# A change to a kernel

A Trainium2 kernel in raw Bass. Each change is traced through the code before it is run; then its result is given, and at the end why.

## The inputs

From the reference program:

~~~python
kernel_name = 'mk_vit_tower_postln_d1_tok_img256_r4_67c5bc'
~~~

The reference program's inputs, by name, type and shape:

~~~text
x: float32 [64, 64, 64, 64]
L0_tok_ln_q_w: float32 [64]
L0_tok_ln_q_b: float32 [64]
L0_tok_Wq: float32 [64, 64]
L0_tok_ln_kv_w: float32 [64]
L0_tok_ln_kv_b: float32 [64]
L0_tok_Wkv: float32 [128, 64]
L0_tok_proj_w: float32 [64, 64]
L0_tok_proj_b: float32 [64]
L0_attn_a: float32 [64]
L0_attn_W_B: float32 [64, 64]
L0_attn_b_B: float32 [64]
L0_attn_W_C: float32 [64, 64]
L0_attn_b_C: float32 [64]
L0_attn_W_D: float32 [64, 64]
L0_attn_b_D: float32 [64]
L0_ffn_sW1: float32 [64, 64]
L0_ffn_sb1: float32 [64]
L0_ffn_sW2: float32 [64, 128]
L0_ffn_sb2: float32 [128]
L0_ffn_sW3: float32 [128, 64]
L0_ffn_sb3: float32 [64]
L0_ffn_eW1: float32 [4, 64, 128]
L0_ffn_eb1: float32 [4, 128]
L0_ffn_eW2: float32 [4, 128, 64]
L0_ffn_eb2: float32 [4, 64]
L0_ffn_eW3: float32 [4, 64, 64]
L0_ffn_eb3: float32 [4, 64]
L0_ffn_gW: float32 [64, 4]
L0_ffn_gb: float32 [4]
~~~

## The kernel

This version passes the check below. Parts that the changes do not touch are left out, as marked.

~~~python
from contextlib import ExitStack
import numpy as np
import concourse.bass as bass
from concourse import mybir
ALU = mybir.AluOpType
ACT = mybir.ActivationFunctionType
AX = mybir.AxisListType
F32 = mybir.dt.float32
P = 128
B, C, H, W = 64, 64, 64, 64
S = 4
N_PIX = S * S
HEADS = 8
D = C // HEADS
HW = (H // S) * (W // S)
PAIRS = B // 2
UNITS = PAIRS
PX = H * W // 2
PT = HW // 2
CH = 512
NJ = PX // CH
E = 4
NF = 4
DT = 1.0 / HW
L = 16
NCK = HW // L
EPS = 1e-5
ITERS = PAIRS // 2
G = 2 * HW // P
K_ONES, K_CEN, K_EYE, K_IND, K_AVG, K_PATCH, K_UP, K_EPS, K_END = 0, 128, 256, 384, 448, 512, 576, 592, 593
V_LNQW, V_LNQB, V_LNKW, V_LNKB, V_PROJB, V_A, V_BB, V_BC, V_BD, N_VEC = range(10)
T_RAW, T_PROJ, T_VEC, T_END = 0, 384, 512, 512 + N_VEC
R_SSM, R_EW1, R_SW1, R_SW2, R_SW3, R_EW2, R_EW3, R_GW, R_B3, R_GB, R_EB, R_END = (
# ... lines 34 to 42 stand in the diff
    k[:, K_ONES:K_CEN] = blocks
    k[:, K_CEN:K_EYE] = np.eye(P) - blocks
    k[:, K_EYE:K_IND] = np.eye(P)
    for b in range(2):
        for p in range(P):
            k[p, K_IND + 32 * b + 16 * b + p // D] = 1.0
            at = K_AVG + 32 * b + 16 * b + HEADS * (p // C)
            k[p, at:at + HEADS] = 1.0 / C
    for p in range(P):
        for b in range(2):
            k[p, K_PATCH + 32 * b + 16 * b + (p % W) // S] = 1.0
    for e in range(E):
        for f in range(E):
            k[:, K_UP + E * e + f] = float(f >= e)
    k[:, K_EPS] = EPS
    return k
def build(nc, t):
    ctx = ExitStack()
    with ctx:
        def sb(name, *shape):
            return ctx.enter_context(nc.sbuf_tensor("sb_" + name, list(shape), F32))
        def sem(name):
            return ctx.enter_context(nc.semaphore(name))
        banks = [ctx.enter_context(nc.psum_tensor(f"bank{i}", [P, CH], F32)) for i in range(8)]
        arena = sb("arena", P, NF * 2 * PX)
        hT = sb("hT", P, PAIRS * HW)
# ... lines 69 to 71 left out
        prodv = sb("prodv", P, 8, CH)
# ... lines 73 to 79 left out
        vstat = sb("vstat", P, CH)
        rstd = sb("rstd", P, CH)
        score = sb("score", P, CH)
        wgt = sb("wgt", P, CH)
# ... lines 84 to 88 left out
        wT = sb("wT", P, 2, CH)
# ... lines 90 to 97 left out
        sv = sb("sv", P, N_SV)
        cz = sb("cz", P, L + 1, 2)
        cv = sb("cv", P, L + 1, 2)
# ... lines 101 to 105 left out
        wssm = rest_w[:, R_SSM:R_EW1].rearrange("p (a n) -> p a n", a=3)
# ... lines 107 to 128 left out
        x = arena[:, :].rearrange("p (m b n) -> p m b n", m=NF, b=2)
# ... lines 130 to 158 left out
        rstd_ready = sem("rstd_ready")
        bias_term_mm = sem("bias_term_mm")
        bias_term_ready = sem("bias_term_ready")
        keys_mm = sem("keys_mm")
        keys_times_q = sem("keys_times_q")
        scores_mm = sem("scores_mm")
        scores_scaled = sem("scores_scaled")
        scores_biased = sem("scores_biased")
        score_max_ready = sem("score_max_ready")
        score_max_spread = sem("score_max_spread")
        scores_shifted = sem("scores_shifted")
        scores_exp = sem("scores_exp")
        exp_summed = sem("exp_summed")
        sum_inverted = sem("sum_inverted")
        inverse_sum_ready = sem("inverse_sum_ready")
        weights_raw = sem("weights_raw")
        weights_ready = sem("weights_ready")
        weights_turned = sem("weights_turned")
        weights_copied = sem("weights_copied")
        values_mm = sem("values_mm")
        values_weighted = sem("values_weighted")
        aggregate_mm = sem("aggregate_mm")
        aggregate_copied = sem("aggregate_copied")
        aggregate_turned = sem("aggregate_turned")
        aggregate_ready = sem("aggregate_ready")
        projected_mm = sem("projected_mm")
# ... lines 185 to 193 stand in the diff
        residual_ready = sem("residual_ready")
        centred_mm = sem("centred_mm")
        centred_squared = sem("centred_squared")
        norm_variance_mm = sem("norm_variance_mm")
        norm_log_ready = sem("norm_log_ready")
        norm_rstd_ready = sem("norm_rstd_ready")
        normed_ready = sem("normed_ready")
        logits_mm = sem("logits_mm")
        logits_biased = sem("logits_biased")
        logits_max = sem("logits_max")
        logits_shifted = sem("logits_shifted")
        logits_exp = sem("logits_exp")
        logits_sum = sem("logits_sum")
        logits_inverse = sem("logits_inverse")
        gates_ready = sem("gates_ready")
        gates_compared = sem("gates_compared")
        ties_found = sem("ties_found")
        ties_counted = sem("ties_counted")
        wins_ready = sem("wins_ready")
        rank_ready = sem("rank_ready")
        gate_max = sem("gate_max")
        gates_shifted = sem("gates_shifted")
        gates_exp = sem("gates_exp")
        picked = sem("picked")
        picked_sum = sem("picked_sum")
# ... lines 219 to 239 left out
        def count(value):
            return max(value, 0) if isinstance(value, int) else value
        def pipeline(eng, step, total):
# ... lines 243 to 245 left out
            with eng.Fori(1, (total - tail) // NF) as k:
# ... lines 247 to 250 left out
        ring = banks[0:3]
        bank_s, bank_sq, bank_mu, bank_ag, bank_t = banks[3:8]
        RING_K, RING_P, RING_V = 1, 9, 10
        mix = arena[:, :]
        pos = [0]
        def cut(n):
            a = mix[:, pos[0]:pos[0] + n]
            pos[0] += n
            return a
        h2 = cut(2 * CH).rearrange("p (i n) -> p i n", i=2)
        sq3 = cut(CH)
        ln3 = cut(CH)
        h1s = cut(CH)
        h1e = cut(8 * CH).rearrange("p (m e n) -> p m e n", m=2, e=E)
        h2s = cut(2 * CH).rearrange("p (m n) -> p m n", m=2)
        h2e = cut(4 * CH).rearrange("p (m q n) -> p m q n", m=2, q=2)
        eprod = cut(2 * CH).rearrange("p (r n) -> p r n", r=2)
        esum2 = cut(CH).rearrange("p (r m e c) -> p r m e c", r=2, m=2, e=2)
        gsum = cut(CH)
        ysb = cut(CH)
        ycen = cut(CH)
        ysq = cut(CH)
        out_t = cut(2 * CH).rearrange("p (i a n) -> p i a n", i=2, a=2)
        lg = cut(32)
        lgx = cut(32)
        gat = cut(32)
        pick = cut(32)
        wmoe = cut(32)
        l8 = cut(8 * 8).rearrange("p (a n) -> p a n", a=8)
        y8 = cut(8 * 4).rearrange("p (a n) -> p a n", a=4)
# ... lines 281 to 298 stand in the diff
        bank_o = banks[6:8]
        def mixture(eng, step):
            for i in range(2):
                step(i, i)
            with eng.Fori(1, ITERS // 2 - 1) as k:
                for p in range(2):
                    step(2 * k + p, p)
            for i in range(ITERS - 2, ITERS):
                step(i, i % 2)
        def fixed(j):
            return min(2 * j + 3, 2 * L)
        block = ctx.enter_context(nc.Block())
        @block.sync
        def _(sp):
            def load(u, m):
                sp.wait_ge(values_mm, count((u - NF) * 8 + 8))
                half = m % 2
                for b in range(2):
                    src = t["x"][(u - half) + b]
                    sp.dma_start(x[:, m, b, :], src[:, half * PX:(half + 1) * PX]).then_inc(x_in[m], 16)
            sp.dma_start(tok_w[:, :], t["tok_w"]).then_inc(tok_in, 16)
            load(0, 0)
            sp.dma_start(const[:, :], t["const"]).then_inc(const_in, 16)
            for u in range(1, NF):
                load(u, u)
            sp.dma_start(rest_w[:, :], t["rest_w"]).then_inc(rest_in, 16)
            with sp.Fori(1, UNITS // NF) as k:
# ... lines 326 to 334 left out
            with sp.Fori(0, ITERS // 2) as k:
# ... lines 336 to 340 left out
        def _(pool):
            def patch_sums(u, m):
# ... lines 343 to 346 left out
                for i in range(2):
                    pool.tensor_tensor(out[i], rows[:, :, 2 * i], rows[:, :, 2 * i + 1], ALU.add).then_inc(row_pairs_added, 1)
                pool.wait_ge(row_pairs_added, 2 * u + 2)
                pool.tensor_tensor(rows2[:, 0, :], rows2[:, 0, :], rows2[:, 1, :], ALU.add).then_inc(rows_added, 1)
# ... lines 351 to 353 left out
                pool.tensor_tensor(two, four[:, :, 0:2], four[:, :, 2:4], ALU.add).then_inc(half_rows_added, 1)
                pool.wait_ge(half_rows_added, u + 1)
                pool.wait_ge(mean_taken, 2 * u)
                pool.tensor_tensor(sum16[:, :], two[:, :, 0], two[:, :, 1], ALU.add).then_inc(patch_summed, 1)
            def softmax(u):
# ... lines 359 to 364 left out
                pool.tensor_tensor(sc, sc, spread(cbias), ALU.add).then_inc(scores_biased, 1)
                pool.wait_ge(score_max_spread, u + 1)
                pool.tensor_tensor(sc, sc, spread(smxs), ALU.subtract).then_inc(scores_shifted, 1)
                pool.wait_ge(scores_exp, u + 1)
                pool.wait_ge(weights_turned, u)
                pool.tensor_tensor(wgt[:, :], score[:, :], rstd[:, :], ALU.mult).then_inc(weights_raw, 1)
                pool.wait_ge(weights_raw, u + 1)
                pool.wait_ge(inverse_sum_ready, u + 1)
                pool.tensor_tensor(wg, wg, spread(srz), ALU.mult).then_inc(weights_ready, 1)
# ... lines 374 to 376 left out
            def step(n, m):
                if not isinstance(n, int) or n + 2 < UNITS:
                    patch_sums(n + 2, (m + 2) % NF)
                if not isinstance(n, int) or n + 1 < UNITS:
                    softmax(n + 1)
            pipeline(pool, step, UNITS)
            def combine(i):
                for g in range(G):
                    pool.wait_ge(experts_weighted, G * i + g + 1)
                    pool.wait_ge(gated_summed, count(G * i + g - 1))
                    pr = eprod[:, g % 2, :].rearrange("p (m e c) -> p m e c", m=2, e=E)
                    half = esum2[:, g % 2]
                    pool.tensor_tensor(half, pr[:, :, 0:2], pr[:, :, 2:4], ALU.add).then_inc(half_summed, 1)
# ... lines 390 to 392 left out
                    pool.tensor_tensor(gsum[:, g * P:(g + 1) * P].rearrange("p (m c) -> p m c", m=2),
                                       half[:, :, 0], half[:, :, 1], ALU.add).then_inc(gated_summed, 1)
            def rows(a):
                return a.rearrange("p (n c) -> p n c", c=C)
            def finish(i, p):
                pool.wait_ge(mean_ready, i + 1)
                pool.tensor_tensor(rows(ycen), rows(ysb), y8[:, 1, :][:, :, None].to_broadcast([P, 8, C]),
                                   ALU.subtract).then_inc(out_centred, 1)
                pool.wait_ge(out_rstd_ready, i + 1)
                pool.wait_ge(stored[p], count((i - p) * (STORE // 2)))
                pool.tensor_tensor(out_t[:, p].rearrange("p a (n c) -> p (a n) c", c=C), rows(ycen),
                                   y8[:, 3, :][:, :, None].to_broadcast([P, 8, C]),
                                   ALU.mult).then_inc(out_ready, 1)
            def mstep(i, p):
                if not isinstance(i, int) or i >= 1:
# ... lines 408 to 412 left out
        def _(act):
            act.preload_act_table_set("natural_log_exp_and_others")
            act.wait_ge(setup_mm, 1)
            act.activation(wqkv[:, :, :].rearrange("p a n -> p (a n)"), banks[0][:, 0:3 * P], ACT.Copy).then_inc(weights_centred, 1)
# ... lines 417 to 420 left out
            def q_rstd(u):
# ... lines 422 to 425 left out
                act.activation(qstat[:, :], qstat[:, :], ACT.Ln, bias=eps).then_inc(q_log_ready, 1)
# ... lines 427 to 429 left out
            def query(u, m):
                act.wait_ge(q_scaled, u + 1)
                act.wait_ge(bias_term_mm, count(u - 1))
                act.wait_ge(keys_times_q, count(8 * u - 8))
                act.activation(qbuf[:, m % 2].rearrange("p b n t -> p (b n) t"),
                               qraw[:, :, None].to_broadcast([P, 2 * PT, S]), ACT.Identity,
                               scale=float(C) ** -0.5, bias=bqkv[:, 0:1]).then_inc(q_ready, 1)
# ... lines 437 to 450 left out
            def pixel_rstd(u):
                act.wait_ge(variance_ready, u + 1)
                act.activation(vstat[:, :], vstat[:, :], ACT.Ln, bias=eps).then_inc(log_ready, 1)
# ... lines 454 to 459 left out
            def copy_w(u, m):
                act.wait_ge(weights_turned, u + 1)
                act.wait_ge(values_weighted, count(8 * u - 8))
# ... lines 463 to 486 left out
            expo(0)
            pixel_mean(1)
            def step(n, m):
                nxt = not isinstance(n, int) or n + 1 < UNITS
                nxt2 = not isinstance(n, int) or n + 2 < UNITS
                prev = not isinstance(n, int) or n >= 1
                if nxt:
                    score_bias(n + 1)
                if prev:
                    copy_agg(n - 1)
                    copy_turned(n - 1)
                if nxt:
                    pixel_rstd(n + 1)
                if nxt2:
                    squares(n + 2, (m + 2) % NF, 0)
                copy_w(n, m)
                if nxt2:
                    squares(n + 2, (m + 2) % NF, 1)
                    take_means(n + 2, (m + 2) % NF)
                    q_rstd(n + 2)
                    query(n + 2, m)
                if nxt:
                    expo(n + 1)
                if nxt2:
                    pixel_mean(n + 2)
            pipeline(act, step, UNITS)
# ... lines 513 to 532 stand in the diff
                act.wait_ge(norm_variance_mm, i)
                act.activation(sq3, bank_cen[:, :], ACT.Square).then_inc(centred_squared, 1)
            def norm_rstd(i):
                act.wait_ge(norm_variance_mm, i + 1)
                act.wait_ge(normed_ready, i)
                act.activation(ln3, bank_var[:, :], ACT.Ln, bias=eps).then_inc(norm_log_ready, 1)
                act.wait_ge(norm_log_ready, i + 1)
                act.activation(ln3, ln3, ACT.Exp, scale=-0.5).then_inc(norm_rstd_ready, 1)
            def relu(i, k):
                act.wait_ge(hidden_mm, 15 * i + k + 1)
                if k == 0:
                    dst, bias = h1s, ebias[:, 6:7]
                elif k < 9:
                    dst, bias = h1e[:, (k - 1) // E, (k - 1) % E], ebias[:, (k - 1) % E:(k - 1) % E + 1]
                elif k < 11:
                    dst, bias = h2s[:, k - 9], ebias[:, 7:8]
                else:
                    dst, bias = h2e[:, (k - 11) // 2, (k - 11) % 2], ebias[:, 4 + (k - 11) % 2:5 + (k - 11) % 2]
                act.activation(dst, ring[k % 3][:, :], ACT.Relu, bias=bias).then_inc(hidden_ready, 1)
            def out_sq(i):
                act.wait_ge(out_centred, i + 1)
                act.wait_ge(out_square_sum, i)
                act.activation(ysq, ycen, ACT.Square).then_inc(out_squared, 1)
            def out_rstd(i):
                act.wait_ge(out_square_sum, i + 1)
                act.activation(y8[:, 2, :], y8[:, 2, :], ACT.Ln, scale=1.0 / C, bias=eps).then_inc(out_log_ready, 1)
# ... lines 559 to 563 left out
            def mstep(i, p):
                nxt = not isinstance(i, int) or i + 1 < ITERS
                prev = not isinstance(i, int) or i >= 1
# ... lines 567 to 595 left out
        def _(pe):
            pe.wait_ge(const_in, 16)
            pe.wait_ge(weights_scaled, 3)
            pe.matmul(banks[0][:, 0:3 * P], centre, scaled[:, :],
                      start=True, stop=True).then_inc(setup_mm, 1)
            pe.matmul(banks[1][:, 0:1], raw[:, 0 * P:1 * P], vec(V_LNQB), start=True, stop=True)
            pe.matmul(banks[1][:, 1:2], raw[:, 1 * P:2 * P], vec(V_LNKB), start=True, stop=True)
            pe.matmul(banks[1][:, 2:3], raw[:, 2 * P:3 * P], vec(V_LNKB), start=True, stop=True).then_inc(setup_mm, 1)
            pe.wait_ge(weights_scaled, 4)
            pe.matmul(banks[2][:, 0:1], projw[:, :], bqkv[:, 2:3], start=True, stop=True).then_inc(setup_mm, 1)
# ... lines 606 to 614 left out
            def head_sums(bank, what, b, src):
                for j in range(NJ):
                    mm = pe.matmul(bank[32 * j:32 * j + 32, :], what, src[:, j * CH:(j + 1) * CH],
# ... lines 618 to 631 left out
            def ring_free(u, idx):
                first = isinstance(u, int) and u <= 1
                last = isinstance(u, int) and u == UNITS - 1
                if idx <= 2:
                    if first:
                        pe.wait_ge(keys_times_q, 8 * u)
                    else:
                        pe.wait_ge(values_weighted, count(8 * (u - 2) + 6 + idx))
                elif idx == 3:
                    pe.wait_ge(bias_term_ready, u + 1)
                elif idx < RING_P:
                    pe.wait_ge(keys_times_q, count(8 * u + idx - 3))
                elif idx == RING_P:
                    if isinstance(u, int) and u >= UNITS - 2:
# ... lines 646 to 648 left out
                elif idx < RING_V + 2:
                    if last:
                        pe.wait_ge(values_weighted, 8 * u)
                    else:
                        pe.wait_ge(keys_times_q, count(8 * (u + 1) + idx - 3))
                elif idx == RING_V + 2:
                    pe.wait_ge(tokens_ready, u)
                else:
                    pe.wait_ge(values_weighted, count(8 * u + idx - RING_V - 2))
# ... lines 658 to 665 left out
            def keys(u, m, c):
                ring_free(u, RING_K + c)
                b, j = c // NJ, c % NJ
                pe.matmul(ring[(RING_K + c) % 3][:, :], wqkv[:, 1, :], x[:, m, b, j * CH:(j + 1) * CH],
# ... lines 670 to 681 left out
            def values(u, m, c):
                ring_free(u, RING_V + c)
                b, j = c // NJ, c % NJ
                for r in range(4):
                    at = j * CH + r * P
                    mm = pe.matmul(ring[(RING_V + c) % 3][:, r * P:(r + 1) * P], x[:, m, b, at:at + P],
# ... lines 688 to 724 left out
            def step(n, m):
                prev = not isinstance(n, int) or n >= 1
                nxt = not isinstance(n, int) or n + 1 < UNITS
                nxt2 = not isinstance(n, int) or n + 2 < UNITS
# ... lines 729 to 736 left out
                    for c in range(2, 5):
                        keys(n + 1, m1, c)
                turn_weights(n)
                if nxt:
                    for c in range(5, 8):
                        keys(n + 1, m1, c)
                if prev:
                    project(n - 1)
                if nxt:
                    scores(n + 1, 0)
                for c in range(8):
                    values(n, m, c)
                    if c == 0 and nxt2:
                        query(n + 2, m2)
                    if c == 1 and nxt:
                        scores(n + 1, 1)
                    if c == 4 and nxt2:
                        pixel_means(n + 2, m2)
                    if c == 5:
                        aggregate(n, 0)
                if nxt2:
                    pixel_squares(n + 2, m2)
                aggregate(n, 1)
            pipeline(pe, step, UNITS)
            turn_aggregate(UNITS - 1)
# ... lines 762 to 785 stand in the diff
                pe.wait_ge(logits_biased, i)
                pe.matmul(bank_var[:, :], ones64, sq3, start=True, stop=True).then_inc(norm_variance_mm, 1)
            def logits(i, p):
                pe.wait_ge(normed_ready, i + 1)
                pe.wait_ge(norm_log_ready, i + 1)
                pe.wait_ge(routing_copied, i)
                for g in range(G):
                    mm = pe.matmul(bank_var[:, 8 * g:8 * g + 8], h2[:, p, tokens_of(g)], gw[:, :],
                                   start=True, stop=True)
                mm.then_inc(logits_mm, 1)
            def ring_use(i, k):
                pe.wait_ge(hidden_ready, count(15 * i + k - 2))
                return ring[k % 3]
            def mstep(i, p):
                nxt = not isinstance(i, int) or i + 1 < ITERS
                if nxt:
                    centre_rows(i + 1)
                pe.matmul(ring_use(i, 0)[:, :], sw1[:, :], h2[:, p, :], start=True, stop=True).then_inc(hidden_mm, 1)
                for k in range(1, 9):
                    pe.matmul(ring_use(i, k)[:, :], ew1[:, (k - 1) // E, (k - 1) % E, :], h2[:, p, :],
                              start=True, stop=True).then_inc(hidden_mm, 1)
                if nxt:
                    variance(i + 1)
                for k in range(9, 11):
                    pe.wait_ge(hidden_ready, 15 * i + 1)
# ... lines 811 to 821 left out
                if nxt:
                    pe.wait_ge(norm_log_ready, i + 2)
                else:
                    pe.wait_ge(logits_biased, i + 1)
                pe.transpose(bank_var[0:32, 0:P], wmoe, eye).then_inc(routing_turned, 1)
                for g in range(G):
                    cols, toks = slice(g * P, (g + 1) * P), tokens_of(g)
                    pe.wait_ge(experts_weighted, count(G * i + g - 1))
                    pe.wait_ge(hidden_ready, 15 * i + 15)
                    for im in range(2):
                        for q in range(2):
                            at = im * 256 + q * P
                            mm = pe.matmul(bank_o[g % 2][:, at:at + P], h2e[:, im, q, toks], ew3[:, q, :],
                                           start=True, stop=True)
                    mm.then_inc(experts_mm, 1)
                    if g == 0:
                        pe.wait_ge(sum_ready, i)
                        pe.wait_ge(routing_copied, i + 1)
                    pe.matmul(bank_base[:, cols], h2[:, p, toks], eye, start=True, stop=False, skip_group_check=True)
                    for im in range(2):
                        pe.matmul(bank_base[:, g * P + C * im:g * P + C * im + C], h2s[:, im, toks], sw3[:, :],
                                  start=False, stop=False, skip_group_check=True)
                    mm = pe.matmul(bank_base[:, cols], wmT[0:33, p, :], b3[0:33, g, :],
                                   start=False, stop=True, skip_group_check=True)
                mm.then_inc(base_done, 1)
# ... lines 847 to 852 stand in the diff
            logits(0, 0)
            mixture(pe, mstep)
        @block.vector
        def _(dve):
            n_coefs = [0]
            def link(ins):
                n_coefs[0] += 1
                ins.then_inc(coefs, 1)
                dve.wait_ge(coefs, n_coefs[0])
            dve.memset(wmT[32:33, :, :], 1.0).then_inc(ones_row, 1)
            dve.wait_ge(tok_in, 16)
            for n, v in ((0, V_LNQW), (1, V_LNKW), (2, V_LNKW)):
                dve.tensor_scalar(scaled[:, n * P:(n + 1) * P], raw[:, n * P:(n + 1) * P], vec(v), None,
                                  ALU.mult).then_inc(weights_scaled, 1)
            def svc(n):
                return sv[:, n:n + 1]
            link(dve.tensor_scalar(svc(SV_A), vec(V_A), DT * DT, None, ALU.mult))
            link(dve.tensor_scalar(svc(SV_S), svc(SV_A), 1.0, None, ALU.add))
            link(dve.reciprocal(svc(SV_S), svc(SV_S)))
            link(dve.scalar_tensor_tensor(svc(SV_NM), svc(SV_A), -1.0, svc(SV_S), ALU.mult, ALU.mult))
            link(dve.tensor_scalar(svc(SV_F), svc(SV_S), DT * DT, None, ALU.mult))
            link(dve.tensor_tensor(svc(SV_FB), svc(SV_F), vec(V_BB), ALU.mult))
            link(dve.tensor_tensor(svc(SV_CD), vec(V_BC), vec(V_BD), ALU.add))
            link(dve.tensor_scalar(svc(SV_NS), svc(SV_S), -1.0, None, ALU.mult))
            link(dve.tensor_scalar(svc(SV_G), svc(SV_S), 1.0, None, ALU.add))
            link(dve.tensor_tensor(svc(SV_G), svc(SV_G), svc(SV_NM), ALU.add))
            for a, n in ((cz, 0), (cz, 1), (cv, 0), (cv, 1)):
                link(dve.memset(a[:, 0, n:n + 1], float((a is cz) == (n == 0))))
            for j in range(L):
                link(dve.tensor_scalar(cacc[:, :], cz[:, j, :], svc(SV_NM), None, ALU.mult))
                link(dve.scalar_tensor_tensor(cv[:, j + 1, :], cv[:, j, :], svc(SV_S), cacc[:, :], ALU.mult, ALU.add))
                link(dve.tensor_tensor(cz[:, j + 1, :], cz[:, j, :], cv[:, j + 1, :], ALU.add))
            assert n_coefs[0] == N_COEFS
            dve.wait_ge(setup_mm, 2)
            dve.tensor_copy(bqkv[:, 1:3], banks[1][:, 1:3]).then_inc(biases_ready, 1)
            dve.tensor_scalar(bqkv[:, 0:1], banks[1][:, 0:1], float(C) ** -0.5, None, ALU.mult).then_inc(biases_ready, 1)
            dve.wait_ge(biases_ready, 2)
            dve.wait_ge(const_in, 16)
            dve.tensor_scalar(indbk[:, :], const[:, K_IND:K_AVG], bqkv[:, 1:2], None, ALU.mult).then_inc(weights_scaled, 1)
            dve.wait_ge(setup_mm, 3)
            dve.tensor_tensor(bqkv[:, 3:4], banks[2][:, 0:1], vec(V_PROJB), ALU.add).then_inc(weights_scaled, 1)
            def query_var(u):
                dve.wait_ge(q_mean_squared, u + 1)
                dve.tensor_tensor(qstat[:, :], bank_sq[:, 2 * PT:4 * PT], qstat[:, :], ALU.subtract).then_inc(q_variance_ready, 1)
            def query_scaled(u):
# ... lines 898 to 900 left out
                dve.tensor_tensor(qraw[:, :], bank_mu[:, 0:2 * PT], qrstd[:, :], ALU.mult).then_inc(q_scaled, 1)
            def pixel_var(u):
                dve.wait_ge(mean_squared, u + 1)
                dve.wait_ge(pixel_square_mm, u + 1)
                dve.tensor_tensor(vstat[:, :], bank_sq[:, :], vstat[:, :], ALU.subtract).then_inc(variance_ready, 1)
            def key_products(u, m, c):
# ... lines 907 to 910 left out
                if j == 0:
                    dve.wait_ge(scores_mm, count(2 * u - 1 + b))
                shape = "p (h s n) -> p h s n"
                q = qbuf[:, m % 2, b, 32 * j:32 * j + 32, :].rearrange("p (h w) t -> p h (w t)", h=2)
                dve.tensor_tensor(prodk[:, b, j * CH:(j + 1) * CH].rearrange(shape, h=2, s=S),
                                  ring[(RING_K + c) % 3][:, :].rearrange(shape, h=2, s=S),
                                  q[:, :, None, :].to_broadcast([P, 2, S, W]),
                                  ALU.mult).then_inc(keys_times_q, 1)
            def score_scale(u):
# ... lines 920 to 922 left out
                dve.tensor_tensor(score[:, :], bank_s[:, :], rstd[:, :], ALU.mult).then_inc(scores_scaled, 1)
# ... lines 924 to 932 left out
            def score_sum(u):
                dve.wait_ge(scores_exp, u + 1)
                dve.tensor_reduce(ssm[:, :].rearrange("p (h w) -> p h w", h=2), by_patch(score), AX.XY,
                                  ALU.add).then_inc(exp_summed, 1)
# ... lines 937 to 943 left out
            def value_products(u, m, c):
# ... lines 945 to 948 left out
                if j == 0:
                    dve.wait_ge(aggregate_mm, count(2 * u - 1 + b))
                k = wT[:, m % 2, :].rearrange("p (r k) -> p r k", r=4)[:, :, 32 * j + 16 * b:32 * j + 16 * b + 16]
                shape = "p (r k d) -> p r k d"
                dve.tensor_tensor(prodv[:, c, :].rearrange(shape, r=4, d=D),
                                  ring[(RING_V + c) % 3][:, :].rearrange(shape, r=4, d=D),
                                  k[:, :, :, None].to_broadcast([P, 4, 16, D]), ALU.mult).then_inc(values_weighted, 1)
            def tokens(u, m):
                dve.wait_ge(projected_mm, u + 1)
                half = m % 2
                pairs = hT[:, :].rearrange("p (g b n) -> p g b n", b=2, n=HW)
                dst = pairs[:, (u - half) // 2, :, half * PT:(half + 1) * PT]
                dve.scalar_tensor_tensor(dst, ring[RING_P % 3][:, 0:2 * PT].rearrange("p (b n) -> p b n", b=2),
                                         bqkv[:, 3:4], means[:, m, 0, :].rearrange("p (b n) -> p b n", b=2),
                                         ALU.add, ALU.add).then_inc(tokens_ready, 1)
# ... lines 964 to 972 left out
            score_sum(0)
            score_inverse(0)
            def step(n, m):
                nxt = not isinstance(n, int) or n + 1 < UNITS
                nxt2 = not isinstance(n, int) or n + 2 < UNITS
                m1 = (m + 1) % NF
                if nxt:
                    pixel_var(n + 1)
                if nxt:
                    for c in range(8):
                        key_products(n + 1, m1, c)
                if not isinstance(n, int) or n >= 1:
                    tokens(n - 1, (m - 1) % NF)
                for c in range(8):
                    value_products(n, m, c)
                    if c == 0 and nxt2:
                        query_var(n + 2)
                    if c == 1 and nxt:
                        score_scale(n + 1)
                    if c == 2 and nxt2:
                        query_scaled(n + 2)
                    if c == 4 and nxt:
                        score_max(n + 1)
                if nxt:
                    score_sum(n + 1)
# ... lines 998 to 1048 stand in the diff
                dve.tensor_tensor(h2[:, p, :], bank_cen[:, :], ln3, ALU.mult).then_inc(normed_ready, 1)
            def by_row(a):
                return a.rearrange("p (n e) -> p n e", e=E)
            def spread(a):
                return a[:, :, None].to_broadcast([P, 8, E])
            def routing(i):
                mx, sm, rc, m1, tot, inv = (l8[:, n, :] for n in range(6))
                dve.wait_ge(logits_mm, i + 1)
                dve.tensor_tensor(by_row(lg), by_row(bank_var[:, 0:32]), gbias[:, None, :].to_broadcast([P, 8, E]),
                                  ALU.add).then_inc(logits_biased, 1)
                dve.wait_ge(logits_biased, i + 1)
                dve.tensor_reduce(mx, by_row(lg), AX.X, ALU.max).then_inc(logits_max, 1)
                dve.wait_ge(logits_max, i + 1)
                dve.tensor_tensor(by_row(lgx), by_row(lg), spread(mx), ALU.subtract).then_inc(logits_shifted, 1)
                dve.wait_ge(logits_exp, i + 1)
                dve.tensor_reduce(sm, by_row(lgx), AX.X, ALU.add).then_inc(logits_sum, 1)
                dve.wait_ge(logits_sum, i + 1)
                dve.reciprocal(rc, sm).then_inc(logits_inverse, 1)
                dve.wait_ge(logits_inverse, i + 1)
                dve.tensor_tensor(by_row(gat), by_row(lgx), spread(rc), ALU.mult).then_inc(gates_ready, 1)
                dve.wait_ge(gates_ready, i + 1)
                dve.tensor_reduce(m1, by_row(gat), AX.X, ALU.max).then_inc(gate_max, 1)
                dve.wait_ge(gate_max, i + 1)
                dve.tensor_tensor(by_row(pick), by_row(gat), spread(m1), ALU.subtract).then_inc(gates_shifted, 1)
                own = by_row(gat)[:, :, :, None].to_broadcast([P, 8, E, E])
                other = by_row(gat)[:, :, None, :].to_broadcast([P, 8, E, E])
# ... lines 1075 to 1080 left out
                dve.tensor_tensor(ti, ti, up, ALU.mult).then_inc(ties_counted, 1)
                dve.wait_ge(ties_counted, i + 1)
                dve.tensor_tensor(beat, beat, tie, ALU.subtract).then_inc(wins_ready, 1)
                dve.wait_ge(wins_ready, i + 1)
                dve.tensor_reduce(by_row(lg), bt, AX.X, ALU.add).then_inc(rank_ready, 1)
                dve.wait_ge(rank_ready, i + 1)
                dve.wait_ge(gates_exp, i + 1)
                dve.scalar_tensor_tensor(pick, lg, 1.5, pick, ALU.is_lt, ALU.mult).then_inc(picked, 1)
                dve.wait_ge(picked, i + 1)
                dve.tensor_reduce(tot, by_row(pick), AX.X, ALU.add).then_inc(picked_sum, 1)
# ... lines 1091 to 1093 left out
                dve.tensor_tensor(by_row(wmoe), by_row(pick), spread(inv), ALU.mult).then_inc(routing_ready, 1)
            def weigh(i, g):
                dve.wait_ge(experts_mm, G * i + g + 1)
                dve.wait_ge(half_summed, count(G * i + g - 1))
                w8 = wmoe[:, 8 * g:8 * g + 8][:, :, None].to_broadcast([P, 8, C])
                dve.tensor_tensor(eprod[:, g % 2, :].rearrange("p (n c) -> p n c", c=C),
                                  bank_o[g % 2][:, :].rearrange("p (n c) -> p n c", c=C), w8,
                                  ALU.mult).then_inc(experts_weighted, 1)
            def rows(a):
                return a.rearrange("p (n c) -> p n c", c=C)
            def total(i):
# ... lines 1105 to 1107 left out
                dve.tensor_tensor(ysb, bank_base[:, :], gsum, ALU.add).then_inc(sum_ready, 1)
                dve.wait_ge(sum_ready, i + 1)
                dve.tensor_reduce(y8[:, 0, :], rows(ysb), AX.X, ALU.add).then_inc(sum_added, 1)
                dve.wait_ge(sum_added, i + 1)
                dve.tensor_scalar(y8[:, 1, :], y8[:, 0, :], 1.0 / C, None, ALU.mult).then_inc(mean_ready, 1)
            def square_sum(i):
                dve.wait_ge(out_squared, i + 1)
                dve.wait_ge(out_rstd_ready, i)
                dve.tensor_reduce(y8[:, 2, :], rows(ysq), AX.X, ALU.add).then_inc(out_square_sum, 1)
            normed(0, 0)
            def mstep(i, p):
                prev = not isinstance(i, int) or i >= 1
# ... lines 1120 to 1124 left out
                if not isinstance(i, int) or i + 1 < ITERS:
# ... lines 1126 to 1131 left out
_OUT = (B, HW, C)
# ... lines 1133 to 1135 left out
def _tokenizer_pack(a):
    out = np.zeros((P, T_END), np.float32)
    wkv = a["L0_tok_Wkv"]
    for n, w in enumerate((a["L0_tok_Wq"], wkv[0:C], wkv[C:2 * C], a["L0_tok_proj_w"])):
        _blocks(out, T_RAW + n * P, w.T)
    for n, name in enumerate(("tok_ln_q_w", "tok_ln_q_b", "tok_ln_kv_w", "tok_ln_kv_b", "tok_proj_b",
# ... lines 1142 to 1145 left out
def _rest_pack(a):
    out = np.zeros((P, R_END), np.float32)
    for n, name in enumerate("BCD"):
# ... lines 1149 to 1151 left out
    for i in range(2):
        r = slice(C * i, C * i + C)
# ... lines 1154 to 1156 left out
        for e in range(E):
            at = R_EW1 + (E * i + e) * P
            out[r, at:at + P] = a["L0_ffn_eW1"][e]
        for q in range(2):
            at = R_EW3 + q * P + C * i
            out[r, at:at + C] = a["L0_ffn_eW3"][2 * q + i]
            out[r, R_EB + 4 + q] = a["L0_ffn_eb2"][2 * q + i]
        for g in range(G):
            at = R_B3 + g * P + C * i
            out[8 * g + E * i:8 * g + E * i + E, at:at + C] = a["L0_ffn_eb3"]
            out[32, at:at + C] = a["L0_ffn_sb3"]
# ... lines 1168 to 1173 left out
def kernel(**inputs):
# ... lines 1175 to 1177 left out
    arrays = {
        "x": np.ascontiguousarray(a["x"]).reshape(PAIRS, P, H * W),
# ... lines 1180 to 1185 left out
    t["out"] = nc.dram_tensor("out", (PAIRS, 2, HW, C), F32, kind="ExternalOutput").ap()
# ... lines 1187 to 1189 left out
~~~

## The check

Each version is built for the chip and then run in the instruction-level simulator with its race detector on. The run must end, and the outputs must be finite and agree with the reference within bounds. A version can fail by a data race, a semaphore race, a deadlock, NaN or inf, wrong values, a read of memory that it has not written, or a refusal by the build. The simulator fills memory that was never written with NaN and refuses most reads of bytes that still belong to an earlier tile.

## Change 1, to the kernel above

~~~diff
--- before.py
+++ after.py
@@ -34,9 +34,11 @@
     0, 384, 1408, 1536, 1792, 1856, 2112, 2368, 2376, 2888, 2892, 2900)
 SV_A, SV_S, SV_NM, SV_F, SV_FB, SV_CD, SV_NS, SV_G, N_SV = range(9)
 N_COEFS = 14 + 3 * L
-N_MIX = 8
+HP = PAIRS * HW // 2
+HS = HP // L
+N_PIECE = HP // CH
 STORE = 4 * 16
-N_RES = L // 2
+N_RES = 4
 def shape_constants():
     k = np.zeros((P, K_END), np.float32)
     blocks = np.kron(np.eye(2), np.ones((C, C))) / C
@@ -185,9 +187,9 @@
         tokens_ready = sem("tokens_ready")
         drive_mm = sem("drive_mm")
         force_ready = sem("force_ready")
-        scan_step = sem("scan_step")
-        carry_step = sem("carry_step")
-        chunk_fixed = sem("chunk_fixed")
+        scan_step = [sem(f"scan_step{h}") for h in range(2)]
+        carry_step = [sem(f"carry_step{h}") for h in range(2)]
+        chunk_fixed = [sem(f"chunk_fixed{h}") for h in range(2)]
         mixed_mm = sem("mixed_mm")
         gelu_ready = sem("gelu_ready")
         silu_ready = sem("silu_ready")
@@ -281,18 +283,20 @@
         beat = cut(P)
         tie = cut(P)
         assert pos[0] <= NF * 2 * PX
-        force = arena[:, 0:PAIRS * HW]
-        z = arena[:, PAIRS * HW:2 * PAIRS * HW]
+        force = arena[:, 0:2 * HP]
+        z = arena[:, 2 * HP:4 * HP]
         vel = xsq[:, 0, 0:CH]
         zin = xsq[:, 0, 2 * CH:3 * CH]
         vin = xsq[:, 0, 3 * CH:4 * CH]
         ctmp = xsq[:, 1, 0:2 * PAIRS]
         def chunk(a, n):
             return a.rearrange("p (n k) -> p n k", k=CH)[:, n, :]
-        def at(j):
-            return slice(j * CH, (j + 1) * CH)
-        def tokens_at(j):
-            return hT[:, :].rearrange("p (n j) -> p j n", j=L)[:, j]
+        def at(h, j):
+            return slice(h * HP + j * HS, h * HP + (j + 1) * HS)
+        def piece(h, n, size=CH):
+            return slice(h * HP + n * size, h * HP + (n + 1) * size)
+        def tokens_at(h, n, steps):
+            return hT[:, h * HP:(h + 1) * HP].rearrange("p (n j) -> p j n", j=L)[:, n * steps:(n + 1) * steps]
         def tokens_of(g):
             return slice((g // 2) * HW + g % 2, (g // 2 + 1) * HW, 2)
         bank_cen, bank_var, bank_base = banks[3], banks[4], banks[5]
@@ -513,20 +517,21 @@
             copy_agg(UNITS - 1)
             copy_turned(UNITS - 1)
             act.wait_ge(coefs, N_COEFS)
-            for j in range(L):
-                act.wait_ge(drive_mm, j + 1)
-                act.activation(force[:, at(j)], banks[j % 2][:, :], ACT.Identity,
+            for n in range(2 * N_PIECE):
+                act.wait_ge(drive_mm, n + 1)
+                act.activation(force[:, piece(0, n)], banks[n % 2][:, :], ACT.Identity,
                                scale=sv[:, SV_F:SV_F + 1], bias=sv[:, SV_FB:SV_FB + 1]).then_inc(force_ready, 1)
-            act.preload_act_table(ACT.Gelu)
-            for j in range(L):
-                act.wait_ge(mixed_mm, j + 1)
-                act.activation(force[:, at(j)], banks[j % N_MIX][:, :], ACT.Gelu,
-                               bias=sv[:, SV_CD:SV_CD + 1]).then_inc(gelu_ready, 1)
-            act.preload_act_table(ACT.Silu)
-            for n in range(N_RES):
-                act.wait_ge(gelu_ready, L)
-                a = force[:, n * 2 * CH:(n + 1) * 2 * CH]
-                act.activation(a, a, ACT.Silu).then_inc(silu_ready, 1)
+            for h in range(2):
+                act.preload_act_table(ACT.Gelu)
+                for n in range(N_PIECE):
+                    act.wait_ge(mixed_mm, N_PIECE * h + n + 1)
+                    act.activation(force[:, piece(h, n)], banks[n][:, :], ACT.Gelu,
+                                   bias=sv[:, SV_CD:SV_CD + 1]).then_inc(gelu_ready, 1)
+                act.preload_act_table(ACT.Silu)
+                act.wait_ge(gelu_ready, N_PIECE * (h + 1))
+                for n in range(N_RES):
+                    a = force[:, piece(h, n, HP // N_RES)]
+                    act.activation(a, a, ACT.Silu).then_inc(silu_ready, 1)
             act.preload_act_table_set("natural_log_exp_and_others")
             def norm_sq(i):
                 act.wait_ge(centred_mm, i + 1)
@@ -762,24 +767,31 @@
             project(UNITS - 1)
             pe.wait_ge(tokens_ready, UNITS)
             pe.wait_ge(rest_in, 16)
-            for j in range(L):
-                pe.wait_ge(force_ready, count(j - 1))
-                pe.matmul(banks[j % 2][:, :], wssm[:, 0, :], tokens_at(j), start=True, stop=True).then_inc(drive_mm, 1)
-            def direct(j):
-                if j < N_MIX:
-                    pe.wait_ge(force_ready, L)
+            for n in range(2 * N_PIECE):
+                pe.wait_ge(force_ready, count(n - 1))
+                pe.matmul(banks[n % 2][:, :], wssm[:, 0, :], tokens_at(n // N_PIECE, n % N_PIECE, 2),
+                          start=True, stop=True).then_inc(drive_mm, 1)
+            def direct(h, n):
+                if h == 0:
+                    pe.wait_ge(force_ready, 2 * N_PIECE)
                 else:
-                    pe.wait_ge(gelu_ready, j - N_MIX + 1)
-                pe.matmul(banks[j % N_MIX][:, :], wssm[:, 2, :], tokens_at(j), start=True, stop=False)
-            for j in range(N_MIX):
-                direct(j)
-            for j in range(L):
-                pe.wait_ge(chunk_fixed, fixed(j))
-                pe.matmul(banks[j % N_MIX][:, :], wssm[:, 1, :], z[:, at(j)], start=False, stop=True).then_inc(mixed_mm, 1)
-                if 1 <= j <= L - N_MIX:
-                    direct(j - 1 + N_MIX)
+                    pe.wait_ge(gelu_ready, n + 1)
+                pe.matmul(banks[n][:, :], wssm[:, 2, :], tokens_at(h, n, 2), start=True, stop=False)
+            for n in range(N_PIECE):
+                direct(0, n)
+            for h in range(2):
+                for n in range(N_PIECE):
+                    pe.wait_ge(chunk_fixed[h], fixed(2 * n + 1))
+                    pe.matmul(banks[n][:, :], wssm[:, 1, :], z[:, piece(h, n)],
+                              start=False, stop=True).then_inc(mixed_mm, 1)
+                    if h == 0 and n > 0:
+                        direct(1, n - 1)
+                if h == 0:
+                    direct(1, N_PIECE - 1)
             def centre_rows(i):
                 pe.wait_ge(normed_ready, i)
+                if isinstance(i, int) and i == 1:
+                    pe.wait_ge(residual_ready, 2 * N_RES)
                 pe.matmul(bank_cen[:, :], centre, chunk(hT[:, :], i), start=True, stop=True).then_inc(centred_mm, 1)
             def variance(i):
                 pe.wait_ge(centred_squared, i + 1)
@@ -847,6 +859,7 @@
                 if nxt:
                     logits(i + 1, (p + 1) % 2)
             pe.wait_ge(residual_ready, N_RES)
+            pe.wait_ge(gelu_ready, 2 * N_PIECE)
             pe.wait_ge(ones_row, 1)
             centre_rows(0)
             variance(0)
@@ -998,51 +1011,84 @@
                     score_inverse(n + 1)
             pipeline(dve, step, UNITS)
             tokens(UNITS - 1, (UNITS - 1) % NF)
-            dve.wait_ge(force_ready, 1)
-            dve.tensor_copy(z[:, at(0)], force[:, at(0)]).then_inc(scan_step, 1)
-            for j in range(1, L):
-                dve.wait_ge(scan_step, 2 * j - 1)
+            def scan_first(h):
+                dve.wait_ge(force_ready, N_PIECE * h + 1)
+                dve.tensor_copy(z[:, at(h, 0)], force[:, at(h, 0)]).then_inc(scan_step[h], 1)
+            def scan_ahead(h, j):
+                dve.wait_ge(scan_step[h], 2 * j - 1)
                 if j + 1 < L:
-                    dve.wait_ge(force_ready, j + 2)
-                    dve.scalar_tensor_tensor(force[:, at(j + 1)], z[:, at(j - 1)], sv[:, SV_NS:SV_NS + 1],
-                                             force[:, at(j + 1)], ALU.mult, ALU.add).then_inc(scan_step, 1)
-                dve.scalar_tensor_tensor(z[:, at(j)], z[:, at(j - 1)], sv[:, SV_G:SV_G + 1], force[:, at(j)],
-                                         ALU.mult, ALU.add).then_inc(scan_step, 1)
-            dve.wait_ge(scan_step, 2 * L - 2)
-            dve.tensor_tensor(vel, z[:, at(L - 1)], z[:, at(L - 2)], ALU.subtract).then_inc(scan_step, 1)
+                    dve.wait_ge(force_ready, N_PIECE * h + (j + 1) // 2 + 1)
+                    dve.scalar_tensor_tensor(force[:, at(h, j + 1)], z[:, at(h, j - 1)], sv[:, SV_NS:SV_NS + 1],
+                                             force[:, at(h, j + 1)], ALU.mult, ALU.add).then_inc(scan_step[h], 1)
+            def scan_on(h, j):
+                dve.wait_ge(scan_step[h], 2 * j - 1)
+                dve.scalar_tensor_tensor(z[:, at(h, j)], z[:, at(h, j - 1)], sv[:, SV_G:SV_G + 1], force[:, at(h, j)],
+                                         ALU.mult, ALU.add).then_inc(scan_step[h], 1)
+            def seqs(a, h):
+                return a[:, h * HS:(h + 1) * HS]
             def start(a, c):
                 return a.rearrange("p (n c) -> p n c", c=NCK)[:, :, c]
-            ends = z[:, at(L - 1)]
-            dve.memset(start(zin, 0), 0.0).then_inc(carry_step, 1)
-            dve.memset(start(vin, 0), 0.0).then_inc(carry_step, 1)
-            dve.wait_ge(scan_step, 2 * L - 1)
-            with dve.Fori(0, (NCK - 1) // 3) as k:
-                for r in range(3):
-                    c = 3 * k + r
-                    done = 12 * k + 4 * r + 2
-                    for o, (coef, loc) in enumerate(((cz, start(ends, c)), (cv, start(vel, c)))):
-                        dve.wait_ge(carry_step, done)
-                        dve.scalar_tensor_tensor(ctmp[:, o * PAIRS:(o + 1) * PAIRS], start(zin, c), coef[:, L, 0:1], loc,
-                                                 ALU.mult, ALU.add).then_inc(carry_step, 1)
-                    for o, (coef, dst) in enumerate(((cz, zin), (cv, vin))):
-                        dve.wait_ge(carry_step, done + 1 + o)
-                        dve.scalar_tensor_tensor(start(dst, c + 1), start(vin, c), coef[:, L, 1:2],
-                                                 ctmp[:, o * PAIRS:(o + 1) * PAIRS],
-                                                 ALU.mult, ALU.add).then_inc(carry_step, 1)
-            dve.wait_ge(carry_step, 2 + 4 * (NCK - 1))
-            for j in range(L + 1):
-                if j < L:
-                    dve.scalar_tensor_tensor(z[:, at(j)], zin, cz[:, j + 1, 0:1], z[:, at(j)],
-                                             ALU.mult, ALU.add).then_inc(chunk_fixed, 1)
+            def scan_last(h):
+                dve.wait_ge(scan_step[h], 2 * L - 2)
+                dve.tensor_tensor(seqs(vel, h), z[:, at(h, L - 1)], z[:, at(h, L - 2)],
+                                  ALU.subtract).then_inc(scan_step[h], 1)
+                dve.memset(start(seqs(zin, h), 0), 0.0).then_inc(carry_step[h], 1)
+                dve.memset(start(seqs(vin, h), 0), 0.0).then_inc(carry_step[h], 1)
+            def tmp(h, o):
+                return ctmp[:, (2 * h + o) * (PAIRS // 2):(2 * h + o + 1) * (PAIRS // 2)]
+            def carry_from(h, c):
+                dve.wait_ge(scan_step[h], 2 * L - 1)
+                dve.wait_ge(carry_step[h], 4 * c + 2)
+                for o, (coef, loc) in enumerate(((cz, z[:, at(h, L - 1)]), (cv, seqs(vel, h)))):
+                    dve.scalar_tensor_tensor(tmp(h, o), start(seqs(zin, h), c), coef[:, L, 0:1], start(loc, c),
+                                             ALU.mult, ALU.add).then_inc(carry_step[h], 1)
+            def carry_to(h, c):
+                for o, (coef, dst) in enumerate(((cz, zin), (cv, vin))):
+                    dve.wait_ge(carry_step[h], 4 * c + 4)
+                    dve.scalar_tensor_tensor(start(seqs(dst, h), c + 1), start(seqs(vin, h), c), coef[:, L, 1:2], tmp(h, o),
+                                             ALU.mult, ALU.add).then_inc(carry_step[h], 1)
+            def fix_z(h, j):
+                dve.wait_ge(carry_step[h], 4 * NCK - 2)
+                dve.scalar_tensor_tensor(z[:, at(h, j)], seqs(zin, h), cz[:, j + 1, 0:1], z[:, at(h, j)],
+                                         ALU.mult, ALU.add).then_inc(chunk_fixed[h], 1)
+            def fix_v(h, j):
+                dve.wait_ge(chunk_fixed[h], max(2 * j, 1))
+                dve.scalar_tensor_tensor(z[:, at(h, j)], seqs(vin, h), cz[:, j + 1, 1:2], z[:, at(h, j)],
+                                         ALU.mult, ALU.add).then_inc(chunk_fixed[h], 1)
+            def residual(h):
+                for n in range(N_RES):
+                    dve.wait_ge(silu_ready, N_RES * h + n + 1)
+                    dst = tokens_at(h, n, L // N_RES)
+                    out = force[:, piece(h, n, HP // N_RES)].rearrange("p (j n) -> p j n", n=HS)
+                    dve.scalar_tensor_tensor(dst, dst, 2.0, out, ALU.mult, ALU.add).then_inc(residual_ready, 1)
+            scan_first(0)
+            for j in range(1, L):
+                scan_ahead(0, j)
+                scan_on(0, j)
+            scan_last(0)
+            scan_first(1)
+            for j in range(1, L):
+                carry_from(0, j - 1)
+                scan_ahead(1, j)
+                carry_to(0, j - 1)
+                scan_on(1, j)
+            scan_last(1)
+            for j in range(L):
+                if j < NCK - 1:
+                    carry_from(1, j)
+                fix_z(0, j)
+                if j < NCK - 1:
+                    carry_to(1, j)
                 if j > 0:
-                    dve.wait_ge(chunk_fixed, max(2 * j - 2, 1))
-                    dve.scalar_tensor_tensor(z[:, at(j - 1)], vin, cz[:, j, 1:2], z[:, at(j - 1)],
-                                             ALU.mult, ALU.add).then_inc(chunk_fixed, 1)
-            for n in range(N_RES):
-                dve.wait_ge(silu_ready, n + 1)
-                dst = hT[:, :].rearrange("p (n j) -> p j n", j=L)[:, 2 * n:2 * n + 2]
-                dve.scalar_tensor_tensor(dst, dst, 2.0, force[:, n * 2 * CH:(n + 1) * 2 * CH].rearrange("p (j n) -> p j n", j=2),
-                                         ALU.mult, ALU.add).then_inc(residual_ready, 1)
+                    fix_v(0, j - 1)
+            fix_v(0, L - 1)
+            for j in range(L):
+                fix_z(1, j)
+                if j > 0:
+                    fix_v(1, j - 1)
+            fix_v(1, L - 1)
+            residual(0)
+            residual(1)
             def normed(i, p):
                 dve.wait_ge(norm_rstd_ready, i + 1)
                 dve.wait_ge(base_done, count(i - 1))
~~~

### Trace

1. Hunks in order.
   - Constants: N_MIX goes. HP=32*256/2=4096, HS=256, N_PIECE=8, N_RES=4 (was 8).
   - `scan_step`, `carry_step` and `chunk_fixed` become pairs, three semaphores more.
   - Views: `force`, `z` and `at` are laid out by half, `piece` is new, and `tokens_at` takes (h, n, steps).
   - ACT: drive evacuation over 16 pieces, then per half 8 Gelu pieces and 4 Silu pieces.
   - PE: drive, `direct` and mixed matmuls by piece, a wait in `centre_rows(1)`, and `gelu_ready` before the mixture.
   - DVE: scan, carry, fix and residual are split by half and interleaved.

2. Space and bounds. The arena has 4*2*2048=16384 columns. `force` is 0..8192 and `z` is 8192..16384, as before. `at(1,15)` is 4096+3840..8192 and `piece(1,7)` is 7680..8192, inside each view. `vel`, `zin` and `vin` hold 512 columns each, two halves of 256. `tmp(1,1)` is 48..64 of the 64 columns of `ctmp`.

3. Drive. `tokens_at(n // 8, n % 8, 2)` takes scan steps 2n' and 2n'+1 of 256 chunks, 512 columns. ACT writes `piece(0, n)`, columns 512n. For n=0 that is at(0,0) and at(0,1). For n=9 it is 4608..5120, at(1,2) and at(1,3), and PE used h=1, n'=1, steps 2 and 3. For n=15 it is at(1,14) and at(1,15). Bank n%2 is reused after `force_ready` n-1, which is the evacuation of n-2. The layouts agree.

4. Is the moving operand legal? It is [P, 2, 256] with element steps 1 and 16, 512 columns into one 2 KiB bank. The partition comes from dim 0, and 512 is the moving limit. The output is written as a flat [P, 512], so the build must match by element count and not by rank. No printed line settles the builder's rank check. The hardware form (start address plus step and count pairs) takes this pattern. This remains a small uncertainty.

5. Scan, half h. `scan_first` waits 8h+1, the piece holding steps 0 and 1, and brings `scan_step[h]` to 1.
   - j=1: `scan_ahead` waits 1 and `force_ready` 8h+2, and piece 1 holds step 2.
   - j=2: it waits 3 and 8h+2, and step 3 is in piece 1.
   - j=14: it waits 27 and 8h+8, and step 15 is in piece 7.
   - j=15: only `scan_on` increments, so the total is 1+28+1=30.

   `scan_last` waits 30 and makes 31. `scan_on(j)` reads z(j-1) and force(j), both inside count 2j-1. The ahead in flight writes force(j+1) only. Every same-engine read after write has its wait.

6. Carry. Two memsets give 2. `carry_from(h,0)` waits `scan_step` 31 and `carry_step` 2, and reaches 4. `carry_to` waits 4 and reaches 6. For c=7 the values are 30, 32, 34. For c=14 they are 58, 60, 62, and 4*NCK-2 is 62. The temporaries of c are overwritten only after 4c+2, when the readers of c-1 are done. The second `carry_to` writes vin(c+1) while the first reads vin(c), different columns. Half 0 gets c=0..14 from j=1..15; half 1 gets c=0..14 from `j < NCK - 1`. Each chain is complete before its `fix_z`.

7. Could a fix change z(15) before the carry reads it? `fix_z(h, j)` waits for 62 on its own half's semaphore. During half 1's carries only `fix_z(0, ...)` and `fix_v(0, ...)` run, on z columns 0..4096. That closes it.

8. Fix counts. The order is z0, z1, v0, z2, v1, so z_j is increment 2j (z0 is 1), v_j is 2j+3, and v15 is 32. `fix_v(j)` waits max(2j,1): j=0 waits 1, j=7 waits 14, j=15 waits 30, each the number of its own `fix_z`. DVE is strict FIFO in the Trainium skill's VectorE/ScalarE queue account, so the counts name definite instructions. PE waits `fixed(2n+1)`: 5 at n=0, 17 at n=3, 32 at n=7, which are v1, v7 and v15. Both steps of each piece are finished.

9. PE banks. `direct(0,n)` opens all eight banks after `force_ready` 16. In half 0, after mixed(0,n), `direct(1, n - 1)` waits `gelu_ready` n, which is the Gelu that read bank n-1. Last, `direct(1,7)` waits 8. Does start=True clear a live group? Each group owns a whole bank, and its old contents have been read. Half 1's second matmul adds to its own bank, and Gelu waits 9..16. Two engines do not meet in one bank.

10. Cycle check. ACT finishes Gelu 0..7 on mixed 1..8, which need `chunk_fixed[0]` and, through the `direct(1, n - 1)` between them, earlier Gelus. PE at `direct(1,7)` needs `gelu_ready` 8, reached before any Silu. DVE needs nothing from PE or ACT between force and `residual(0)`, which follows both halves' fixes. Half 1's mixed matmuls therefore have their inputs. No cycle forms.

11. Silu and residual. Silu waits 8 or 16 and works on 1024 columns; `silu_ready` runs 1..4 and 5..8. `residual(h)` waits 4h+n+1. `tokens_at(h, n, 4)` is [P,4,256] and `out` is [P,4,256], steps 4n..4n+3 on both sides. Does it overwrite `hT` under a direct matmul? `silu_ready` 1 implies `gelu_ready` 8, hence mixed 8 and all `direct(0, .)`; `silu_ready` 5 implies mixed 16. Gelu's writes into `force` come after that half's scan, through `chunk_fixed`.

12. The mixture now starts at `residual_ready` 4, while force half 1 (arena 4096..8192) may still be read. Which mixture writes come early?
    - `centre_rows(0)` reads chunk 0, columns 0..512 of half 0, complete.
    - `sq3` is 1024..1536 and `ln3` 1536..2048, both force half 0. Their residual reads are covered by count 4 through `centred_mm`.
    - `h2` is 0..1024, written by DVE after `norm_rstd_ready`, which carries the same order.
    - `h1e` is 2560..6656 and does reach half 1. Its ReLU needs `hidden_mm`, issued in `mstep(0)` after `centre_rows(1)`, which waits `residual_ready` 8. `i` is an int there, because the first two steps of `mixture` are unrolled.
    - `lg` starts at 14336, in z half 1. PE's reads of it are finished by `pe.wait_ge(gelu_ready, 2 * N_PIECE)`, ahead of `logits_mm`.

13. Banks at that start: `bank_cen` is bank 3 and `bank_var` bank 4. The same `gelu_ready` 16 wait orders the half 1 Gelu reads before PE writes them. Chunks 8..15 of `hT` are read only after `centre_rows(1)`. ACT reaches `norm_sq(0)` after its own Silus in program order, on other columns.

14. Numerics. Each half scales and accumulates with the same coefficients as before: `SV_NS`, `SV_G`, then cz/cv at L, then cz at j+1. A half is 16 whole 256-token sequences (4096/256), each with 16 chunks of 16, so `start(..., 0)` zeroes exactly the sequence beginnings. No carry crosses the halves.

15. Weighing. Counts, layouts and bank reuse all close. The riskiest new access is the early mixture beside unfinished half 1 work. It is closed by the `residual_ready` wait of `2 * N_RES` in `centre_rows(1)` and by the `gelu_ready` wait of 16. The residue is the builder's view of a three-dimensional moving operand against a flat output. The forecast is a pass.

Verdict before the run: it passes the check (chance of passing: 88 in 100).

### Result

The version passed the check.

## Why change 1 passed

A near version failed with a data race:

~~~text
PsumBankConflict: PSUM bank conflict (core 0): PE WRITE(bank3) and the earlier Activation READ(bank3) both use PSUM bank 3, partitions 0-31, and nothing orders them: the earlier instruction is Activation instruction #545 and engine PE is only synchronized with Activation instructions through #541.
Prior Instruction I-1353 : ACT Activation wait:S[mixed_mm]>=12 out=[dt.float32@sb_arena_set+5632:[[16384, 128], [1, 512]]] in=[dt.float32@bank3_set:[[512, 128], [1, 512]], dt.float32@sb_sv_set+5:[[8, 128], [1, 1]], 1, 0] func=ActivationFunctionType.Gelu  update:S[gelu_ready]++1
[cut]
~~~

From that version to this one:

~~~diff
--- before.py
+++ after.py
@@ -860,4 +860,5 @@
                     logits(i + 1, (p + 1) % 2)
             pe.wait_ge(residual_ready, N_RES)
+            pe.wait_ge(gelu_ready, 2 * N_PIECE)
             pe.wait_ge(ones_row, 1)
             centre_rows(0)
~~~

The delicate place is the start of the mixture. `pe.wait_ge(residual_ready, N_RES)` now waits for 4, which only half 0's residuals supply. Those depend on half 0's Silus, not on half 1's Gelus. `centre_rows(0)` then writes `bank_cen`, which is `banks[3]`, and half 1's Gelu for n=3 reads `banks[3]`.

The added `pe.wait_ge(gelu_ready, 2 * N_PIECE)` waits for 16, the last Gelu of both halves, so every read of the eight banks is complete. Without it, PE's last `gelu_ready` wait is the one for 8 in `direct(1, N_PIECE - 1)`.

The message shows exactly this. The earlier read waits on `mixed_mm` 12 = 8+3+1 and its output starts at arena column 5632 = 4096+3*512, so it is half 1, n=3, Activation #545. PE is ordered only through #541, likely half 0's last Silu, reached through `residual_ready`. The PE write is likely `centre_rows(0)`; the message does not name it.

The deciding rule comes from the message and the Trainium skill's PSUM page: two engines must not use one bank and quadrant unordered. The skill says the chip raises `PSUM_COLLISION` and does not stall. A chip run of either version is not run.

The trace in hindsight. The forecast was right. Step 13 decided it: the `gelu_ready` 16 wait orders half 1's Gelu reads before PE writes banks 3 and 4, which is the protection whose absence the near version shows. Step 12 adds that the same wait protects z half 1 before `lg` is written. One clause of step 13 is loose: `norm_sq(0)` is on other columns only against half 1's Silus. `sq3` (1024..1536) lies in the columns of half 0's second Silu, so there the `residual_ready` wait, reached through `centred_mm`, keeps it safe. Step 4 rested on an open question about the builder, whether a [P, 2, 256] moving operand may feed a flat [P, 512] output; the pass settles that the build accepts it.

To carry over. When a phase is split into halves and the next phase starts after the first, check that the starting wait covers the second half's last reads of every PSUM bank that the next phase writes; a count that proves only the first half's data ready does not.
